# A change to a kernel

A Trainium2 kernel in Tile for eight cores. Each change is traced through the code before it is run; then its result is given, and at the end why.

## The inputs

From the reference program:

~~~python
kernel_name = 'mk_xattn_ffn_d1_seqx_r8_776fa1'
_drawn_inputs = setup_float32
def setup_float32(seed: int=0):
    np.random.seed(seed)
    _w = jnp.asarray
    def _rec_inputs():
        import jax
        import jax.numpy as jnp
        _rk = jax.random.key(0)
        x = 7.22e-05 + 1 * jax.random.normal(jax.random.fold_in(_rk, 1), (16, 128, 256), jnp.float32)
        _lenS = 128 - jax.random.randint(jax.random.fold_in(_rk, 7), (16,), 0, max(1, 128 // 4) + 1, jnp.int32)
        _lenS2 = 128 - jax.random.randint(jax.random.fold_in(_rk, 8), (16,), 0, max(1, 128 // 4) + 1, jnp.int32)
        _ctx_512P = jax.random.normal(jax.random.fold_in(_rk, 11), (16, 16, 64), jnp.float32)
        _ctx_512c = jax.random.dirichlet(jax.random.fold_in(_rk, 511), 0.3 * jnp.ones((16,), jnp.float32), (16, 128))
        _ctx_512t = jnp.einsum('bsk,bkd->bsd', _ctx_512c, _ctx_512P)
        _ctx_512t = _ctx_512t * jax.lax.rsqrt(jnp.mean(jnp.square(_ctx_512t)) + 1e-12) * 0.953939
        ctx_512 = -0.000514642 + 1.00011 * (_ctx_512t + 0.3 * jax.random.normal(jax.random.fold_in(_rk, 611), (16, 128, 64), jnp.float32))
        return (x, ctx_512)
    x, ctx_512 = _rec_inputs()
    def _L0_xattn_setup():
        import jax, jax.numpy as jnp
        import numpy as np
        import math
        NUM_Q_HEADS = 32
        NUM_KV_HEADS = 8
        key = jax.random.key(0)
        k1, k2, k3 = jax.random.split(key, 3)
        B, S, E = (2, 256, 256)
        kv_E = NUM_KV_HEADS * (E // NUM_Q_HEADS)
        q = jax.random.normal(k1, (B, S, E), dtype=jnp.float32)
        k = jax.random.normal(k2, (B, S, kv_E), dtype=jnp.float32)
        v = jax.random.normal(k3, (B, S, kv_E), dtype=jnp.float32)
        return {'q': q, 'k': k, 'v': v}
    _L0_xattn_all = _L0_xattn_setup()
    _L0_xattn_in = {k: v for k, v in _L0_xattn_all.items() if k in ()}
    del _L0_xattn_all
    def _L0_ffn_setup():
        import jax, jax.numpy as jnp
        import numpy as np
        NUM_ACT = 2
        key = jax.random.key(0)
        k1, k2, k3, k4, k5 = jax.random.split(key, 5)
        B, S, D, I, E = (4, 64, 256, 512, 8)
        x = jax.random.normal(k1, (B, S, D), dtype=jnp.float32)
        gate_w = jax.random.normal(k2, (E, D), dtype=jnp.float32) * 0.02
        w1 = jax.random.normal(k3, (E, I, D), dtype=jnp.float32) * 0.02
        w2 = jax.random.normal(k4, (E, D, I), dtype=jnp.float32) * 0.02
        w3 = jax.random.normal(k5, (E, I, D), dtype=jnp.float32) * 0.02
        return {'x': x, 'gate_w': gate_w, 'w1': w1, 'w2': w2, 'w3': w3}
    _L0_ffn_all = _L0_ffn_setup()
    _L0_ffn_in = {k: v for k, v in _L0_ffn_all.items() if k in ('gate_w', 'w1', 'w2', 'w3')}
    del _L0_ffn_all
    return {'x': x, 'ctx_512': ctx_512, 'L0_ffn_gate_w': _L0_ffn_in['gate_w'], 'L0_ffn_w1': _L0_ffn_in['w1'], 'L0_ffn_w2': _L0_ffn_in['w2'], 'L0_ffn_w3': _L0_ffn_in['w3']}
def setup_float32(seed=0):
    import zlib
    import numpy as np
    out = dict(_drawn_inputs(seed))
    spreads = {}
    factors = {'L0_ffn_gate_w': 5.254, 'L0_ffn_w1': 4.615, 'L0_ffn_w2': 4.568, 'L0_ffn_w3': 4.567}
    for name, (base, spread) in spreads.items():
        noise = np.random.default_rng([zlib.crc32(name.encode()), seed]).standard_normal(out[name].shape)
        drawn = base * np.exp(spread * noise) if base else spread * noise
        out[name] = jnp.asarray(drawn.astype(out[name].dtype))
    for name, factor in factors.items():
        out[name] = (out[name] * factor).astype(out[name].dtype)
    return out
def setup_inputs():
    return {k: jnp.asarray(v).astype(jnp.bfloat16) for k, v in setup_float32(0).items()}
~~~

## The kernel

This version passes the check below.

~~~python
import numpy as np
import ml_dtypes
from concourse import bass, mybir
AF = mybir.ActivationFunctionType
OP = mybir.AluOpType
AX = mybir.AxisListType
F32 = mybir.dt.float32
F16 = mybir.dt.float16
I32 = mybir.dt.int32
BF = mybir.dt.bfloat16
PSUM = bass.MemoryType.PSUM
R8 = ("core_a", "core_b", "hbm")
SCALE = float(1.0 / np.sqrt(8.0))
K2MAX = 198.0
def input_shard_spec():
    return {
        "x": (R8, None, None),
        "ctx_512": (R8, None, None),
        "L0_ffn_w1": (R8, None, None),
        "L0_ffn_w2": (R8, None, None),
        "L0_ffn_w3": (R8, None, None),
    }
def slow_path(tc, S):
    nc = tc.nc
    V, A, T, G = nc.vector, nc.scalar, nc.tensor, nc.gpsimd
    xs, cs, idf, gT, wall = S["xs"], S["cs"], S["idf"], S["gT"], S["wall"]
    with tc.tile_pool(name="sl", bufs=1) as sl, tc.tile_pool(name="sps", bufs=1, space=PSUM) as sp:
        q = sl.tile([128, 2, 256], F32, name="sq")
        kf = sl.tile([128, 2, 64], F32, name="skf")
        o = sl.tile([128, 2, 256], F32, name="so")
        mv = sl.tile([128, 2, 2], F32, name="smv")
        st = sl.tile([128, 6], F32, name="sst")
        r = sl.tile([128, 2], F32, name="sr")
        x1 = sl.tile([128, 2, 256], F32, name="sx1")
        xT = sl.tile([128, 2, 2, 128], BF, name="sxT")
        xT32 = sl.tile([128, 2, 2, 128], F32, name="sxT32")
        gt = sl.tile([128, 2, 8], F32, name="sgt")
        def ln(dst, src):
            for b in range(2):
                V.bn_stats(st[:], src[:, b, :])
                V.bn_aggr(mv[:, b, :], st[:])
            V.tensor_scalar(r[:], mv[:, :, 1], 1e-5, None, OP.add)
            for b in range(2):
                G.tensor_tensor(r[:, b:b + 1], r[:, b:b + 1], S["mh"], OP.pow)
            for b in range(2):
                V.tensor_scalar(dst[:, b, :], src[:, b, :], mv[:, b, 0:1], r[:, b:b + 1], OP.subtract, OP.mult)
        ln(q, xs)
        V.tensor_copy(kf[:], cs[:])
        qt = sl.tile([8, 5, 128], F32, name="sqt")
        mx = sl.tile([128, 4], F32, name="smx")
        pe = sl.tile([128, 4, 128], F32, name="spe")
        pt = sl.tile([128, 4, 128], F32, name="spt")
        sm = sl.tile([128, 4], F32, name="ssm")
        xk = sl.tile([128, 40], F32, name="sxk")
        ov = sl.tile([128, 32], F32, name="sov")
        ps5 = sp.tile([8, 4, 128], F32, name="sps5")
        ps6 = sp.tile([8, 128], F32, name="sps6")
        pss = sp.tile([128, 4, 128], F32, name="spss")
        pso = sp.tile([128, 4, 8], F32, name="spso")
        for b in range(2):
            with tc.For_i(0, 8, 1) as kh:
                V.tensor_copy(xk[:, 0:32], q[:, b, bass.ds(kh * 32, 32)])
                V.tensor_copy(xk[:, 32:40], kf[:, b, bass.ds(kh * 8, 8)])
                for g in range(4):
                    T.transpose(ps5[:, g, :], xk[:, g * 8:g * 8 + 8], idf)
                T.transpose(ps6[:], xk[:, 32:40], idf)
                V.tensor_copy(qt[:, 0:4, :], ps5[:])
                V.tensor_copy(qt[:, 4, :], ps6[:])
                for g in range(4):
                    T.matmul(pss[:, g, :], qt[:, g, :], qt[:, 4, :], start=True, stop=True)
                V.reduce_max(mx[:], pss[:], axis=AX.X)
                V.tensor_tensor(pe[:], pss[:], mx[:].unsqueeze(2).to_broadcast([128, 4, 128]), OP.subtract)
                A.activation(pe[:], pe[:], AF.Exp, scale=SCALE)
                V.reduce_sum(sm[:], pe[:], axis=AX.X)
                V.reciprocal(sm[:], sm[:])
                for g in range(4):
                    T.transpose(pss[:, g, :], pe[:, g, :], idf)
                V.tensor_copy(pt[:], pss[:])
                for g in range(4):
                    T.matmul(pso[:, g, :], pt[:, g, :], xk[:, 32:40], start=True, stop=True)
                V.tensor_tensor(ov[:].rearrange("p (g d) -> p g d", d=8), pso[:],
                                sm[:].unsqueeze(2).to_broadcast([128, 4, 8]), OP.mult)
                V.tensor_copy(o[:, b, bass.ds(kh * 32, 32)], ov[:])
        V.tensor_tensor(x1[:], o[:], xs[:], OP.add)
        ln(q, x1)
        tp = sp.tile([128, 2, 128], F32, name="stp")
        lg = sp.tile([128, 8], F32, name="slg")
        m8 = sl.tile([128, 8], F32, name="sm8")
        ex = sl.tile([128, 8], F32, name="sex")
        dn = sl.tile([128, 1], F32, name="sdn")
        for b in range(2):
            for k in range(2):
                T.transpose(tp[:, k, :], q[:, b, k * 128:(k + 1) * 128], idf)
            V.tensor_copy(xT32[:, :, b, :], tp[:])
            V.tensor_copy(xT[:, :, b, :], tp[:])
            for k in range(2):
                T.matmul(lg[:], xT32[:, k, b, :], gT[:, k, :], start=(k == 0), stop=(k == 1))
            V.max(m8[:], lg[:])
            V.tensor_scalar(ex[:], lg[:], m8[:, 0:1], None, OP.subtract)
            A.activation(ex[:], ex[:], AF.Exp)
            V.scalar_tensor_tensor(gt[:, b, :], lg[:], m8[:, 1:2], ex[:], OP.is_ge, OP.mult)
            V.reduce_sum(dn[:], gt[:, b, :], axis=AX.X)
            V.reciprocal(dn[:], dn[:])
            V.tensor_scalar(gt[:, b, :], gt[:, b, :], dn[:], None, OP.mult)
        we = sl.tile([128, 4, 768], BF, name="swe")
        ge = sl.tile([128, 2], F32, name="sge")
        s1 = sl.tile([128, 256], BF, name="ss1")
        hT = sl.tile([128, 4, 256], BF, name="shT")
        h13 = sp.tile([128, 2, 256], F32, name="sh13")
        yp = sp.tile([128, 2, 256], F32, name="syp")
        with tc.For_i(0, 8, 1) as e:
            for c in range(4):
                V.tensor_copy(we[:, c, :], wall[c][:, bass.ds(e, 1), :].rearrange("p o f -> p (o f)"))
            V.tensor_copy(ge[:], gt[:, :, bass.ds(e, 1)].rearrange("p b o -> p (b o)"))
            for c in range(4):
                for j in range(2):
                    for k in range(2):
                        T.matmul(h13[:, j, :], we[:, c, (j * 2 + k) * 128:(j * 2 + k + 1) * 128],
                                 xT[:, k].rearrange("p b t -> p (b t)"), start=(k == 0), stop=(k == 1))
                A.activation(s1[:], h13[:, 0, :], AF.Silu)
                V.tensor_tensor(hT[:, c, :], h13[:, 1, :], s1[:], OP.mult)
            for b in range(2):
                for c in range(4):
                    T.matmul(yp[:, b, :], hT[:, c, b * 128:(b + 1) * 128], we[:, c, 512:768], start=(c == 0), stop=(c == 3))
                V.scalar_tensor_tensor(x1[:, b, :], yp[:, b, :], ge[:, b:b + 1], x1[:, b, :], OP.mult, OP.add)
        V.tensor_copy(S["x1"][:], x1[:])
        for h in range(2):
            V.memset(S["xg"][h][:], 0.0)
        for t in S["zero"]:
            V.memset(t[:], 0.0)
        V.memset(S["mk1"][:], 1.0)
        A.activation(s1[:, 0:1], mv[:, 0, 0:1], AF.Silu)
def kernel(tc, ins, outs):
    nc = tc.nc
    x, ctx, gate = ins["x"], ins["ctx_512"], ins["L0_ffn_gate_w"]
    w1, w2, w3 = ins["L0_ffn_w1"], ins["L0_ffn_w2"], ins["L0_ffn_w3"]
    out = outs[0]
    V, A, T, G = nc.vector, nc.scalar, nc.tensor, nc.gpsimd
    ET = mybir.EngineType
    eye = np.eye(128, dtype=np.float32)
    up = np.triu(np.ones((128, 128), np.float32))
    one = np.ones((128, 128), np.float32)
    iot = np.tile(np.arange(1, 129, dtype=np.float32)[None], (128, 1))
    gm = np.zeros((128, 4), np.float32)
    for p in range(128):
        gm[p, (p // 8) % 4] = 1.0
    ca_d = nc.inline_tensor(eye.astype(np.float16), name="c_a")
    cs_d = nc.inline_tensor(np.concatenate([gm, np.full((128, 1), -0.5, np.float32), np.full((128, 1), np.e, np.float32), eye[:, 0:8]], 1).copy(), name="c_s")
    cb_d = nc.inline_tensor(np.concatenate([eye, up, one, iot], 1).astype(ml_dtypes.bfloat16), name="c_b")
    cf_d = nc.inline_tensor(eye.copy(), name="c_f")
    with tc.tile_pool(name="sb", bufs=1) as sb, tc.tile_pool(name="wk", bufs=2) as wk:
        cs = sb.tile([128, 2, 64], BF, name="cs")
        nc.scalar.dma_start(out=cs[:], in_=ctx.rearrange("b p d -> p b d"))
        xs = sb.tile([128, 2, 256], BF, name="xs")
        nc.sync.dma_start(out=xs[:], in_=x.rearrange("b p d -> p b d"))
        cm4 = sb.tile([128, 14], F32, name="cm4")
        nc.scalar.dma_start(out=cm4[:], in_=cs_d[:])
        idh = sb.tile([128, 128], F16, name="idh")
        nc.sync.dma_start(out=idh[:], in_=ca_d[:])
        gw = sb.tile([8, 256], BF, name="gw")
        nc.sync.dma_start(out=gw[:], in_=gate[:, :])
        w1n = sb.tile([128, 4, 256], BF, name="w1n")
        w3n = sb.tile([128, 4, 256], BF, name="w3n")
        w2n = sb.tile([128, 2, 512], BF, name="w2n")
        cb = sb.tile([128, 512], BF, name="cb")
        cf = sb.tile([128, 128], F32, name="cf")
        nc.sync.dma_start(out=cb[:], in_=cb_d[:])
        nc.gpsimd.dma_start(out=w1n[:], in_=w1.rearrange("e (c p) d -> p (e c) d", p=128))
        nc.sync.dma_start(out=w3n[:], in_=w3.rearrange("e (c p) d -> p (e c) d", p=128))
        nc.gpsimd.dma_start(out=w2n[:], in_=w2.rearrange("e (c p) i -> p (e c) i", p=128))
        nc.sync.dma_start(out=cf[:], in_=cf_d[:])
        idb, upt, ones, iota = cb[:, 0:128], cb[:, 128:256], cb[:, 256:384], cb[:, 384:512]
        idf, mh, ebase, id8 = cf[:], cm4[:, 4:5], cm4[:, 5:6], cm4[0:8, 6:14]
        wmine = [sb.tile([128, 768], BF, name=f"wmine{c}") for c in range(4)]
        wall = [sb.tile([128, 8, 768], BF, name=f"wall{c}") for c in range(4)]
        qT = [sb.tile([128, 2, 128], F16, name=f"qT{b}") for b in range(2)]
        kpad = [sb.tile([128, 4, 2, 128], F16, name=f"kpad{b}") for b in range(2)]
        va = sb.tile([128, 2, 8, 9], BF, name="va")
        gT = sb.tile([128, 2, 8], F32, name="gT")
        x1 = sb.tile([128, 2, 256], F32, name="x1")
        xn = [sb.tile([128, 256], BF, name=f"xn{b}") for b in range(2)]
        mk = [sb.tile([128, 8], BF, name=f"mk{b}") for b in range(2)]
        gb = [sb.tile([128, 8], BF, name=f"gb{b}") for b in range(2)]
        P = [sb.tile([128, 8, 128], BF, name=f"P{b}") for b in range(2)]
        ST = [sb.tile([128, 8, 128], BF, name=f"ST{b}") for b in range(2)]
        xg = [sb.tile([128, 2, 512], BF, name=f"xg{h}") for h in range(2)]
        gsl = sb.tile([128, 8], F32, name="gsl")
        ob = [sb.tile([128, 256], BF, name=f"ob{b}") for b in range(2)]
        flag = sb.tile([1, 1], I32, name="flag")
        warm = sb.tile([128, 512], BF, name="warm")
        lgh = [sb.tile([128, 8], F32, name=f"lgh{b}") for b in range(2)]
        m8 = [sb.tile([128, 8], F32, name=f"m8{b}") for b in range(2)]
        r2 = [sb.tile([128, 1], F32, name=f"r2{b}") for b in range(2)]
        mv2 = [sb.tile([128, 2], F32, name=f"mv2{b}") for b in range(2)]
        st2 = [sb.tile([128, 2, 6], F32, name=f"st2{b}") for b in range(2)]
        kmx = sb.tile([1, 1], F32, name="kmx")
        V.memset(warm[:], 0.0)
        G.memset(va[:], 1.0)
        def gates(b):
            d = wk.tile([128, 1], F32, name="gd")
            ed = wk.tile([128, 1], F32, name="ged")
            g1 = wk.tile([128, 1], F32, name="gg1")
            g2 = wk.tile([128, 1], F32, name="gg2")
            t = wk.tile([128, 8], F32, name="gt")
            V.tensor_scalar(d[:], m8[b][:, 1:2], m8[b][:, 0:1], r2[b][:], OP.subtract, OP.mult)
            G.tensor_tensor(ed[:], ebase, d[:], OP.pow)
            V.tensor_scalar(g1[:], ed[:], 1.0, None, OP.add)
            V.reciprocal(g1[:], g1[:])
            V.tensor_tensor(g2[:], ed[:], g1[:], OP.mult)
            V.tensor_tensor(g1[:], g1[:], g2[:], OP.subtract)
            V.tensor_scalar(t[:], lgh[b][:], m8[b][:, 0:1], g1[:], OP.is_ge, OP.mult)
            V.scalar_tensor_tensor(gb[b][:], mk[b][:], g2[:], t[:], OP.mult, OP.add)
        with tc.tile_pool(name="ps_tr", bufs=2, space=PSUM) as ptr, \
             tc.tile_pool(name="ps_sc", bufs=2, space=PSUM) as psc, \
             tc.tile_pool(name="ps_av", bufs=2, space=PSUM) as pav, \
             tc.collective(replica_groups=[list(range(8))], shared_outs=[w[:] for w in wall], sems=4) as cc, \
             tc.manual_schedule(engines={ET.PE, ET.Activation, ET.DVE, ET.Pool}):
            nc.scalar.preload_act_table(AF.Exp)
            wps = psc.tile([128, 2, 512], F32, name="sc")
            for i in range(6):
                T.matmul(wps[:, 0, :], warm[:, 0:128], warm[:], start=True, stop=True)
            def w_tr(c):
                tp = ptr.tile([128, 768], BF, name="tr")
                for wi, wn in ((0, w1n), (1, w3n)):
                    for k in range(2):
                        T.transpose(tp[:, (wi * 2 + k) * 128:(wi * 2 + k + 1) * 128], wn[:, c, k * 128:(k + 1) * 128], idb)
                for k in range(2):
                    T.transpose(tp[:, 512 + k * 128:640 + k * 128], w2n[:, k, c * 128:(c + 1) * 128], idb)
                return tp
            def w_send(c, tp, eng):
                (A.copy if eng is A else V.tensor_copy)(wmine[c][:], tp[:])
                return cc.remote_dma_broadcast_einops(wall[c][:], wmine[c][:], remote_sem=cc.sems[c], repeat="R p f -> S p R f")
            csr = cs[:].rearrange("p b (k d) -> p b k d", d=8)
            kd = [wk.tile([128, 8, 4, 8], F16, name="kd") for b in range(2)]
            mv = [wk.tile([128, 2], F32, name="mv") for b in range(2)]
            rs1 = [wk.tile([128, 1], F32, name="rs1") for b in range(2)]
            kps, qps = {}, {}
            def kdup(b):
                V.tensor_copy(kd[b][:], csr[:, b].unsqueeze(2).to_broadcast([128, 8, 4, 8]))
            def ktr(b):
                kps[b] = ptr.tile([128, 2, 128], F16, name="tr")
                for hf in range(2):
                    T.transpose(kps[b][:, hf, :], kd[b][:, hf * 4:(hf + 1) * 4, :, :].rearrange("p k s d -> p (k s d)"), idh[:])
                if b == 0:
                    for g in range(2, 4):
                        A.activation(kpad[b][:, g], kps[b][:], AF.Copy, scale=cm4[:, g:g + 1])
            def kmul(b):
                for g in range(4):
                    if b or g < 2:
                        V.tensor_scalar(kpad[b][:, g], kps[b][:], cm4[:, g:g + 1], None, OP.mult)
            def qtr(b):
                qps = ptr.tile([128, 2, 128], F16, name="tr")
                V.tensor_scalar(q[b][:], xs[:, b, :], mv[b][:, 0:1], rs1[b][:], OP.subtract, OP.mult)
                for hf in range(2):
                    T.transpose(qps[:, hf, :], q[b][:, hf * 128:(hf + 1) * 128], idh[:])
                (V.tensor_copy if b else A.copy)(qT[b][:], qps[:])
            scs, pts, opss = {}, {}, {}
            def qk(i):
                b, hf, rp = i // 4, (i // 2) % 2, i % 2
                sc = scs[i] = psc.tile([128, 2, 512], F32, name="sc")
                for g in range(4):
                    for rr in range(2):
                        r = rp * 2 + rr
                        T.matmul(sc[:, rr, g * 128:(g + 1) * 128],
                                 kpad[b][32 * r:32 * r + 32, g, hf, :],
                                 qT[b][32 * r:32 * r + 32, hf, :],
                                 start=True, stop=True, tile_position=(32 * r, 0))
            def ex(i):
                pts[i] = wk.tile([128, 2, 512], BF, name="pT")
                A.activation(pts[i][:], scs[i][:], AF.Exp, scale=SCALE)
            def av(i):
                b, hf, rp = i // 4, (i // 2) % 2, i % 2
                if rp == 0:
                    opss[i // 2] = pav.tile([128, 17, 9], F32, name="ops")
                ops = opss[i // 2]
                for rr in range(2):
                    kh = rp * 2 + rr
                    for g in range(4):
                        T.matmul(ops[:, kh * 4 + g, :], pts[i][:, rr, g * 128:(g + 1) * 128], va[:, b, hf * 4 + kh, :], start=True, stop=True)
            xts = {}
            def half_a(h):
                b, hf = h // 2, h % 2
                ops = opss[h]
                rs = wk.tile([128, 16], F32, name="rs")
                V.reciprocal(rs[:], ops[:, 0:16, 8])
                o = wk.tile([128, 16, 8], F32, name="o")
                V.tensor_tensor(o[:], ops[:, 0:16, 0:8], rs[:].unsqueeze(2).to_broadcast([128, 16, 8]), OP.mult)
                xh = x1[:, b, hf * 128:(hf + 1) * 128]
                V.tensor_tensor(xh, o[:].rearrange("p h d -> p (h d)"), xs[:, b, hf * 128:(hf + 1) * 128], OP.add)
                V.bn_stats(st2[b][:, hf, :], xh)
            def half_t(h, copy):
                b, hf = h // 2, h % 2
                xps = ptr.tile([128, 128], F32, name="tr")
                T.transpose(xps[:], x1[:, b, hf * 128:(hf + 1) * 128], idf)
                xts[h] = wk.tile([128, 128], F32, name="xT")
                copy(xts[h][:], xps[:])
            def half_l(h):
                b, hf = h // 2, h % 2
                lg = opss[h][:, 16, 0:8]
                T.matmul(lg, xts[h][:], gT[:, hf, :], start=True, stop=True)
                if hf == 0:
                    V.tensor_copy(lgh[b][:], lg)
                else:
                    V.tensor_tensor(lgh[b][:], lgh[b][:], lg, OP.add)
            def ln2(b):
                ve2 = wk.tile([128, 1], F32, name="ve2")
                V.bn_aggr(mv2[b][:], st2[b][:].rearrange("p h s -> p (h s)"))
                V.tensor_scalar(ve2[:], mv2[b][:, 1:2], 1e-5, None, OP.add)
                G.tensor_tensor(r2[b][:], ve2[:], mh, OP.pow)
                G.tensor_scalar(xn[b][:], x1[:, b, :], mv2[b][:, 0:1], r2[b][:], OP.subtract, OP.mult)
            def top2(b):
                V.max(m8[b][:], lgh[b][:])
                V.tensor_scalar(mk[b][:], lgh[b][:], m8[b][:, 1:2], None, OP.is_ge)
            pos = {}
            def cums(b):
                cps = ptr.tile([128, 8], F32, name="tr")
                if b:
                    T.matmul(cps[:], ones, mk[0][:], start=True, stop=False)
                T.matmul(cps[:], upt, mk[b][:], start=(b == 0), stop=True)
                pos[b] = wk.tile([128, 8], F32, name="pos")
                V.tensor_tensor(pos[b][:], cps[:], mk[b][:], OP.mult)
            def hot(b, es):
                for e in es:
                    V.tensor_scalar(P[b][:, e, :], iota, pos[b][:, e:e + 1], None, OP.is_equal)
            def gather(hf, gx, bs):
                for k in range(2):
                    for b in bs:
                        T.matmul(gx[:, k, :], xn[b][:, k * 128:(k + 1) * 128],
                                 P[b][:, hf * 4:(hf + 1) * 4, :].rearrange("p e s -> p (e s)"), start=(b == 0), stop=(b == 1))
            st = [wk.tile([128, 6], F32, name="st") for b in range(2)]
            ve = [wk.tile([128, 1], F32, name="ve") for b in range(2)]
            q = [wk.tile([128, 256], F16, name="q") for b in range(2)]
            V.bn_stats(st[0][:], xs[:, 0, :])
            V.bn_aggr(mv[0][:], st[0][:])
            V.tensor_scalar(ve[0][:], mv[0][:, 1:2], 1e-5, None, OP.add)
            G.tensor_tensor(rs1[0][:], ve[0][:], mh, OP.pow)
            kdup(0)
            kdup(1)
            ktr(0)
            V.bn_stats(st[1][:], xs[:, 1, :])
            ktr(1)
            qtr(0)
            kmul(0)
            V.bn_aggr(mv[1][:], st[1][:])
            V.tensor_scalar(ve[1][:], mv[1][:, 1:2], 1e-5, None, OP.add)
            G.tensor_tensor(rs1[1][:], ve[1][:], mh, OP.pow)
            qk(0)
            ex(0)
            qk(1)
            ex(1)
            kmul(1)
            G.tensor_copy(va[:, :, :, 0:8], csr)
            ks = wk.tile([128, 128], F32, name="ks")
            G.tensor_tensor(ks[:], cs[:].rearrange("p b f -> p (b f)"), cs[:].rearrange("p b f -> p (b f)"), OP.mult)
            qtr(1)
            gmn = wk.tile([8, 1], F32, name="gmn")
            gwc = wk.tile([8, 256], F32, name="gwc")
            V.reduce_sum(gmn[:], gw[:], axis=AX.X)
            V.tensor_scalar(gmn[:], gmn[:], 1.0 / 256, None, OP.mult)
            V.tensor_scalar(gwc[:], gw[:], gmn[:], None, OP.subtract)
            qk(2)
            ex(2)
            av(0)
            tp0 = w_tr(0)
            qk(3)
            ex(3)
            av(1)
            inc = w_send(0, tp0, V)
            half_a(0)
            qk(4)
            ex(4)
            av(2)
            gps = ptr.tile([128, 2, 8], F32, name="tr")
            for k in range(2):
                T.transpose(gps[:, k, :], gwc[:, k * 128:(k + 1) * 128], id8)
            V.tensor_copy(gT[:], gps[:])
            half_t(0, V.tensor_copy)
            tp1 = w_tr(1)
            qk(5)
            ex(5)
            half_l(0)
            av(3)
            w_send(1, tp1, V)
            half_a(1)
            qk(6)
            ex(6)
            av(4)
            half_t(1, V.tensor_copy)
            ln2(0)
            kr = wk.tile([128, 16], F32, name="kr")
            km = wk.tile([128, 1], F32, name="km")
            V.reduce_sum(kr[:], ks[:].rearrange("p (k d) -> p k d", d=8), axis=AX.X)
            V.reduce_max(km[:], kr[:], axis=AX.X)
            qk(7)
            ex(7)
            half_l(1)
            av(5)
            kp = ptr.tile([1, 128], F32, name="tr")
            T.transpose(kp[:], km[:], idf)
            top2(0)
            half_a(2)
            V.reduce_max(kmx[:], kp[:], axis=AX.X)
            av(6)
            cums(0)
            half_t(2, V.tensor_copy)
            hot(0, range(0, 4))
            av(7)
            half_l(2)
            half_a(3)
            tp2 = w_tr(2)
            w_send(2, tp2, A)
            half_t(3, A.copy)
            nc.scalar.preload_act_table(AF.Silu)
            ln2(1)
            hot(0, range(4, 8))
            half_l(3)
            top2(1)
            tp3 = w_tr(3)
            cums(1)
            gx0 = psc.tile([128, 2, 512], F32, name="sc")
            gx1 = psc.tile([128, 2, 512], F32, name="sc")
            hot(1, range(0, 8))
            w_send(3, tp3, A)
            cnt = ptr.tile([128, 8], F32, name="tr")
            for b in range(2):
                T.matmul(cnt[:], ones, mk[b][:], start=(b == 0), stop=(b == 1))
            gather(0, gx0, range(2))
            gather(1, gx1, range(2))
            cm = wk.tile([1, 1], F32, name="cm")
            V.reduce_max(cm[:], cnt[0:1, :], axis=AX.X)
            V.tensor_scalar(cm[:], cm[:], 128.5, None, OP.is_gt)
            V.scalar_tensor_tensor(flag[:], kmx[:], K2MAX, cm[:], OP.is_gt, OP.add)
            A.copy(xg[0][:, 0, :], gx0[:, 0, :])
            V.tensor_copy(xg[0][:, 1, :], gx0[:, 1, :])
            A.copy(xg[1][:, 0, :], gx1[:, 0, :])
            V.tensor_copy(xg[1][:, 1, :], gx1[:, 1, :])
            for c in range(4):
                cc.wait_inc(cc.sems[c], inc, acquire=[wall[c][:]])
            slow = nc.values_load(flag[:], min_val=0, max_val=2)
        with tc.If(slow != 0):
            slow_path(tc, dict(xs=xs, cs=cs, idf=idf, mh=mh, gT=gT, wall=wall, x1=x1, xg=xg,
                              zero=[lgh[1], m8[1], r2[1], gb[0]], mk1=mk[1]))
        with tc.tile_pool(name="ps_h", bufs=4, space=PSUM) as ph, \
             tc.tile_pool(name="ps_y", bufs=1, space=PSUM) as py:
            ypt = [py.tile([128, 2, 256], F32, name=f"y{i}") for i in range(4)]
            gates(0)
            gates(1)
            def up_unit(c, hf):
                h1 = ph.tile([128, 4, 128], F32, name="h")
                h3 = ph.tile([128, 4, 128], F32, name="h")
                for j in range(4):
                    e = hf * 4 + j
                    for hh, o0 in ((h1, 0), (h3, 256)):
                        for k in range(2):
                            T.matmul(hh[:, j, :], wall[c][:, e, o0 + k * 128:o0 + (k + 1) * 128],
                                     xg[hf][:, k, j * 128:(j + 1) * 128], start=(k == 0), stop=(k == 1))
                s1 = wk.tile([128, 4, 128], BF, name="s1")
                A.activation(s1[:], h1[:], AF.Silu)
                hT = wk.tile([128, 4, 128], BF, name="hT")
                V.tensor_tensor(hT[:], h3[:], s1[:], OP.mult)
                return c, hf, hT
            def down_unit(c, hf, hT):
                for j in range(4):
                    e = hf * 4 + j
                    T.matmul(ypt[e // 2][:, e % 2, :], hT[:, j, :], wall[c][:, e, 512:768],
                             start=(c == 0 and e % 2 == 0), stop=(c == 3 and e % 2 == 1))
            prev = None
            for c in range(4):
                for hf in range(2):
                    cur = up_unit(c, hf)
                    if prev:
                        down_unit(*prev)
                    prev = cur
                if c == 1:
                    for b in range(2):
                        tp = ph.tile([128, 8, 128], BF, name="h")
                        for e in range(8):
                            T.transpose(tp[:, e, :], P[b][:, e, :], idb)
                        V.tensor_copy(ST[b][:], tp[:])
                    gsp = ph.tile([128, 8], F32, name="h")
                    for e in range(8):
                        for b in range(2):
                            T.matmul(gsp[:, e:e + 1], P[b][:, e, :], gb[b][:, e:e + 1], start=(b == 0), stop=(b == 1))
                    V.tensor_copy(gsl[:], gsp[:])
            down_unit(*prev)
            ysb = [sb.tile([128, 256], BF, name=f"ysb{e}") for e in range(8)]
            for e in range(8):
                if e % 2:
                    V.tensor_scalar(ysb[e][:], ypt[e // 2][:, e % 2, :], gsl[:, e:e + 1], None, OP.mult)
                else:
                    A.activation(ysb[e][:], ypt[e // 2][:, e % 2, :], AF.Copy, scale=gsl[:, e:e + 1])
            fin = [ph.tile([128, 256], F32, name="h") for b in range(2)]
            every = [sb.tile([128, 8, 256], BF, name=f"every{b}") for b in range(2)]
            for hf in range(2):
                for b in range(2):
                    for e in range(hf * 4, hf * 4 + 4):
                        T.matmul(fin[b][:], ST[b][:, e, :], ysb[e][:], start=(e == 0), stop=(e == 7))
            with tc.collective(replica_groups=[list(range(8))], shared_outs=[t[:] for t in every], sems=2) as cc:
                for b in range(2):
                    V.tensor_tensor(ob[b][:], fin[b][:], x1[:, b, :], OP.add)
                    inc = cc.remote_dma_broadcast_einops(every[b][:], ob[b][:], remote_sem=cc.sems[b], repeat="R p f -> S p R f")
                for b in range(2):
                    cc.wait_inc(cc.sems[b], inc, acquire=[every[b][:]])
            ov = out.rearrange("(r b) p d -> p r b d", b=2)
            nc.sync.dma_start(out=ov[:, :, 0, :], in_=every[0][:])
            nc.scalar.dma_start(out=ov[:, :, 1, :], in_=every[1][:])
~~~

## The check

Each version is built for the chip and then run in the instruction-level simulator with its race detector on. The run must end, and the outputs must be finite and agree with the reference within bounds. A version can fail by a data race, a semaphore race, a deadlock, NaN or inf, wrong values, a read of memory that it has not written, or a refusal by the build. The simulator fills memory that was never written with NaN and refuses most reads of bytes that still belong to an earlier tile. Tile gives a tile its slot at its first write; tiles of one tag take their slots in the order in which the code first writes them, while other ready work may be reordered; a deadlock over slots is found when the kernel is built. The race detector takes semaphore waits and drains, with what follows from them, as order. Queue order serves between TensorE's matmuls and transposes, except in the row-tile case below; on another engine it does not order a compute instruction's write after an earlier compute instruction's read, whatever the distance. It also counts as data races, when nothing orders them, two engines on one PSUM bank and 32-partition quadrant, reads included; two matmuls from different row tiles of one tiling mode into one bank and quadrant; and two Pool instructions in which different Q7 cores both read or both write the same 16 partitions, the cores being counted from each operand's start partition. A wait on an engine's compute instruction covers its earlier compute instructions. Most reads of SBUF or PSUM bytes last written under another tensor's name are refused, padding included.

## Change 1, to the kernel above

~~~diff
--- before.py
+++ after.py
@@ -217,7 +217,7 @@
              tc.manual_schedule(engines={ET.PE, ET.Activation, ET.DVE, ET.Pool}):
             nc.scalar.preload_act_table(AF.Exp)
             wps = psc.tile([128, 2, 512], F32, name="sc")
-            for i in range(6):
+            for i in range(7):
                 T.matmul(wps[:, 0, :], warm[:, 0:128], warm[:], start=True, stop=True)
             def w_tr(c):
                 tp = ptr.tile([128, 768], BF, name="tr")
@@ -249,8 +249,8 @@
                     if b or g < 2:
                         V.tensor_scalar(kpad[b][:, g], kps[b][:], cm4[:, g:g + 1], None, OP.mult)
             def qtr(b):
-                qps = ptr.tile([128, 2, 128], F16, name="tr")
-                V.tensor_scalar(q[b][:], xs[:, b, :], mv[b][:, 0:1], rs1[b][:], OP.subtract, OP.mult)
+                qps = pav.tile([128, 2, 128], F16, name="ops")
+                (G if b else V).tensor_scalar(q[b][:], xs[:, b, :], mv[b][:, 0:1], rs1[b][:], OP.subtract, OP.mult)
                 for hf in range(2):
                     T.transpose(qps[:, hf, :], q[b][:, hf * 128:(hf + 1) * 128], idh[:])
                 (V.tensor_copy if b else A.copy)(qT[b][:], qps[:])
@@ -258,6 +258,7 @@
             def qk(i):
                 b, hf, rp = i // 4, (i // 2) % 2, i % 2
                 sc = scs[i] = psc.tile([128, 2, 512], F32, name="sc")
+                T.matmul(sc[:, 0, :], warm[:, 0:128], warm[:], start=True, stop=True)
                 for g in range(4):
                     for rr in range(2):
                         r = rp * 2 + rr
@@ -268,11 +269,13 @@
             def ex(i):
                 pts[i] = wk.tile([128, 2, 512], BF, name="pT")
                 A.activation(pts[i][:], scs[i][:], AF.Exp, scale=SCALE)
+            def o9(h):
+                return opss[h][:, 0:144].rearrange("p (h d) -> p h d", d=9)
             def av(i):
                 b, hf, rp = i // 4, (i // 2) % 2, i % 2
                 if rp == 0:
-                    opss[i // 2] = pav.tile([128, 17, 9], F32, name="ops")
-                ops = opss[i // 2]
+                    opss[i // 2] = pav.tile([128, 512], F32, name="ops")
+                ops = o9(i // 2)
                 for rr in range(2):
                     kh = rp * 2 + rr
                     for g in range(4):
@@ -280,7 +283,7 @@
             xts = {}
             def half_a(h):
                 b, hf = h // 2, h % 2
-                ops = opss[h]
+                ops = o9(h)
                 rs = wk.tile([128, 16], F32, name="rs")
                 V.reciprocal(rs[:], ops[:, 0:16, 8])
                 o = wk.tile([128, 16, 8], F32, name="o")
@@ -290,14 +293,15 @@
                 V.bn_stats(st2[b][:, hf, :], xh)
             def half_t(h, copy):
                 b, hf = h // 2, h % 2
-                xps = ptr.tile([128, 128], F32, name="tr")
-                T.transpose(xps[:], x1[:, b, hf * 128:(hf + 1) * 128], idf)
+                xps = opss[h][:, 160:288]
+                T.transpose(xps, x1[:, b, hf * 128:(hf + 1) * 128], idf)
                 xts[h] = wk.tile([128, 128], F32, name="xT")
-                copy(xts[h][:], xps[:])
+                copy(xts[h][:], xps)
             def half_l(h):
+                T.matmul(opss[h][:, 144:152], xts[h][:], gT[:, h % 2, :], start=True, stop=True)
+            def half_s(h):
                 b, hf = h // 2, h % 2
-                lg = opss[h][:, 16, 0:8]
-                T.matmul(lg, xts[h][:], gT[:, hf, :], start=True, stop=True)
+                lg = opss[h][:, 144:152]
                 if hf == 0:
                     V.tensor_copy(lgh[b][:], lg)
                 else:
@@ -313,15 +317,16 @@
                 V.tensor_scalar(mk[b][:], lgh[b][:], m8[b][:, 1:2], None, OP.is_ge)
             pos = {}
             def cums(b):
-                cps = ptr.tile([128, 8], F32, name="tr")
+                cps = opss[2 * b + 1][:, 288:296]
                 if b:
-                    T.matmul(cps[:], ones, mk[0][:], start=True, stop=False)
-                T.matmul(cps[:], upt, mk[b][:], start=(b == 0), stop=True)
-                pos[b] = wk.tile([128, 8], F32, name="pos")
-                V.tensor_tensor(pos[b][:], cps[:], mk[b][:], OP.mult)
-            def hot(b, es):
-                for e in es:
-                    V.tensor_scalar(P[b][:, e, :], iota, pos[b][:, e:e + 1], None, OP.is_equal)
+                    T.matmul(cps, ones, mk[0][:], start=True, stop=False)
+                T.matmul(cps, upt, mk[b][:], start=(b == 0), stop=True)
+                pos[b] = wk.tile([128, 8], BF, name="pos")
+                V.tensor_tensor(pos[b][:], cps, mk[b][:], OP.mult)
+            def hot(b, e0, e1):
+                n = e1 - e0
+                V.tensor_tensor(P[b][:, e0:e1, :], iota.unsqueeze(1).to_broadcast([128, n, 128]),
+                                pos[b][:, e0:e1].unsqueeze(2).to_broadcast([128, n, 128]), OP.is_equal)
             def gather(hf, gx, bs):
                 for k in range(2):
                     for b in bs:
@@ -344,20 +349,19 @@
             V.bn_aggr(mv[1][:], st[1][:])
             V.tensor_scalar(ve[1][:], mv[1][:, 1:2], 1e-5, None, OP.add)
             G.tensor_tensor(rs1[1][:], ve[1][:], mh, OP.pow)
+            gmn = wk.tile([8, 1], F32, name="gmn")
+            gwc = wk.tile([8, 256], F32, name="gwc")
+            A.activation(gwc[:], gw[:], AF.Copy, scale=1.0 / 256, accum_out=gmn[:])
             qk(0)
             ex(0)
             qk(1)
             ex(1)
             kmul(1)
             G.tensor_copy(va[:, :, :, 0:8], csr)
+            qtr(1)
             ks = wk.tile([128, 128], F32, name="ks")
             G.tensor_tensor(ks[:], cs[:].rearrange("p b f -> p (b f)"), cs[:].rearrange("p b f -> p (b f)"), OP.mult)
-            qtr(1)
-            gmn = wk.tile([8, 1], F32, name="gmn")
-            gwc = wk.tile([8, 256], F32, name="gwc")
-            V.reduce_sum(gmn[:], gw[:], axis=AX.X)
-            V.tensor_scalar(gmn[:], gmn[:], 1.0 / 256, None, OP.mult)
-            V.tensor_scalar(gwc[:], gw[:], gmn[:], None, OP.subtract)
+            G.tensor_scalar(gwc[:], gw[:], gmn[:], None, OP.subtract)
             qk(2)
             ex(2)
             av(0)
@@ -373,15 +377,16 @@
             gps = ptr.tile([128, 2, 8], F32, name="tr")
             for k in range(2):
                 T.transpose(gps[:, k, :], gwc[:, k * 128:(k + 1) * 128], id8)
+            half_t(0, V.tensor_copy)
             V.tensor_copy(gT[:], gps[:])
-            half_t(0, V.tensor_copy)
             tp1 = w_tr(1)
             qk(5)
             ex(5)
+            av(3)
             half_l(0)
-            av(3)
+            half_a(1)
             w_send(1, tp1, V)
-            half_a(1)
+            half_s(0)
             qk(6)
             ex(6)
             av(4)
@@ -397,29 +402,32 @@
             av(5)
             kp = ptr.tile([1, 128], F32, name="tr")
             T.transpose(kp[:], km[:], idf)
+            half_s(1)
             top2(0)
             half_a(2)
             V.reduce_max(kmx[:], kp[:], axis=AX.X)
             av(6)
             cums(0)
             half_t(2, V.tensor_copy)
-            hot(0, range(0, 4))
+            tp2 = w_tr(2)
             av(7)
             half_l(2)
             half_a(3)
-            tp2 = w_tr(2)
+            half_s(2)
             w_send(2, tp2, A)
             half_t(3, A.copy)
             nc.scalar.preload_act_table(AF.Silu)
             ln2(1)
-            hot(0, range(4, 8))
+            hot(0, 0, 8)
             half_l(3)
+            half_s(3)
             top2(1)
             tp3 = w_tr(3)
             cums(1)
             gx0 = psc.tile([128, 2, 512], F32, name="sc")
             gx1 = psc.tile([128, 2, 512], F32, name="sc")
-            hot(1, range(0, 8))
+            hot(1, 0, 4)
+            hot(1, 4, 8)
             w_send(3, tp3, A)
             cnt = ptr.tile([128, 8], F32, name="tr")
             for b in range(2):
~~~

### Trace

1. The hunks in order.
 - Warm-up loop: 6 to 7 matmuls into `wps` (`ps_sc`).
 - `qtr`: `qps` moves from `ptr` tag "tr" to `pav` tag "ops"; for b=1 the normalisation moves to Pool.
 - `qk`: one extra full-array matmul into `sc[:, 0, :]`.
 - `o9`, `av`, `half_a`: "ops" becomes `[128, 512]` F32, and columns 0:144 are viewed as 16×9.
 - `half_t`, `half_l`, `half_s`: the x transpose goes to columns 160:288 and the logits to 144:152 of `opss[h]`; the DVE read of the logits is split off into `half_s`.
 - `cums`: its output goes to `opss[2 * b + 1][:, 288:296]`, and `pos` becomes BF.
 - `hot`: one broadcast `tensor_tensor` per range of experts.
 - Gate centring: an ACT `accum_out` plus a Pool subtract replace three DVE instructions; `qtr(1)` moves ahead of `ks`.
 - Call order: `half_t(0)`, `av(3)`, `half_a(1)`, `half_s(..)`, `w_tr(2)` and the `hot` calls move.

2. Warm-up and `qk`. The seventh matmul repeats a write with `start=True, stop=True`. In `qk` the added `T.matmul(sc[:, 0, :], warm[:, 0:128], warm[:], start=True, stop=True)` uses all 128 rows and 512 columns, which is one bank. Next, for `rr=0`, come four 32-row matmuls at columns 0:128 up to 384:512 of that bank. Can zeros survive? No: each has `start=True`, and together they cover all 512 columns. Can two row tiles of one mode collide? Bank 0 of one `sc` receives only `r = rp*2` in 32-row mode, and the warm matmul is in full-array mode, so queue order serves. The next user of the slot comes after `ex(i)` has read it.

3. `qtr(1)` on Pool. `q[1]` and `xs` are in SBUF, and the scalars `mv[1][:, 0:1]` and `rs1[1]` are SBUF F32, written before the call. No PSUM operand is given to Pool. All operands start at partition 0, so each Q7 core keeps to its own partitions. Legal.

4. Gate centring. `A.activation(gwc[:], gw[:], AF.Copy, scale=1.0 / 256, accum_out=gmn[:])` writes gw/256 and accumulates its sum, which is the row mean. The Trainium skill states that the accumulator output adds the fp32 results along the free dimension. `gmn` is F32. Then `G.tensor_scalar(gwc[:], gw[:], gmn[:], None, OP.subtract)` overwrites `gwc` with gw minus mean, the same value as before. `gw` has long been loaded. The transposes into `gps` come later in the code. Closed.

5. Is BF `pos` exact? `cps*mk` is an integer of at most 256 over two blocks of 128 tokens, and bf16 holds every integer up to 256. `iota` is bf16 1..128. A count above 128 sets `flag` anyway. `hot` compares `iota` over `[128, n, 128]` with `pos` broadcast along the last dimension, which yields the same one-hot `P[b][:, e, :]`. The values hold.

6. Columns of the merged bank: 0:144 attention, 144:152 logits, 160:288 transpose, 288:296 cumulative counts. They are disjoint, and 512 F32 is exactly one 2 KiB bank. Does a `start` inside the bank break an open group? Only `cums(1)` accumulates over two matmuls, and nothing is issued on PE between those two. The other writes are single `start=True, stop=True` groups or transposes. Clearing bits leaves the data. Accesses by two engines to the same bank fall within one tile, which Tile serialises. No wrong values here.

7. Slots of tag "tr", two buffers, first writes in order: `kps[0]`, `kps[1]`, `tp0`, `gps`, `tp1`, `kp`, `tp2`, `tp3`, `cnt`. `tp0` waits for `kps[0]` (the ACT copies and `kmul(0)`, earlier). `gps` waits for `kps[1]` (`kmul(1)`, earlier). `tp1` waits for `tp0` (`w_send(0)`, earlier). `kp` waits for `gps` (the `gT` copy, earlier). `tp2` waits for `tp1` (`w_send(1)`, earlier). `tp3` waits for `kp` (the `kmx` reduction, earlier). `cnt` waits for `tp2` (`w_send(2, tp2, A)`, earlier). Every release precedes its claimant in the code.

8. Slots of tag "ops". The line `tc.tile_pool(name="ps_av", bufs=2, space=PSUM) as pav` is untouched. First writes in order: `qps(0)` slot 0, `qps(1)` slot 1, `opss[0]` at `av(0)` slot 0, `opss[1]` at `av(2)` slot 1, `opss[2]` at `av(4)` slot 0, `opss[3]` at `av(6)` slot 1.
 - `av(0)` needs `qps(0)` released: `A.copy` into `qT[0]`, earlier.
 - `av(2)` needs `qps(1)` released: `V.tensor_copy` into `qT[1]`, earlier.
 - `av(4)` needs `opss[0]` released. Its accessors are `av(0)`, `av(1)`, `half_a(0)`, `half_t(0)`, `half_l(0)` and `half_s(0)`. The last stands before `qk(6)`, so before `av(4)`. No `cums` uses index 0.
 - `av(6)` needs `opss[1]` released. Its accessors are `av(2)`, `av(3)`, `half_a(1)`, `half_t(1)`, `half_l(1)`, `half_s(1)`, and then `cums(0)`, since `opss[2 * b + 1]` with b=0 is `opss[1]`.

9. Where does `cums(0)` stand? The printed order is `half_s(1)`, `top2(0)`, `half_a(2)`, `V.reduce_max(kmx[:], ...)`, `av(6)`, `cums(0)`. In `av(6)`, i=6 gives rp=0, so `opss[3] = pav.tile([128, 512], F32, name="ops")` is made there and first written by its matmuls. At that moment slot 0 holds `opss[2]`, whose `av(5)` is done but whose `half_t(2)`, `half_l(2)` and `half_s(2)` are still to come. Slot 1 holds `opss[1]`, still to be written by `T.matmul(cps, upt, mk[b][:], ...)` and read by the `V.tensor_tensor` into `pos[0]`. Both slots are occupied.

10. Can the two be exchanged? A tile's release depends on all its accessors, so the slot of `opss[1]` is not free until `pos[0]` has been formed. The matmul of `cums(0)` is on PE, behind the matmuls of `av(6)`, also on PE. The block runs under `tc.manual_schedule(engines={ET.PE, ET.Activation, ET.DVE, ET.Pool})`, which names PE as an engine whose order is the written one. So `av(6)` waits for a slot that only a later PE instruction can free: a cycle. Data dependence alone would let `cums(0)` run first, since it needs only `mk[0]` from `top2(0)`, but the manual order puts it second. Before the change, `cums` took a "tr" tile and `opss[1]` was finished at `half_l(1)`, so the same position of `av(6)` was harmless.

11. Does the other slot rescue it? `opss[2]` is still used by `half_t(2)` through `half_s(2)`, all after `av(6)`. No. For b=1, `cums(1)` uses `opss[3]`, after which no "ops" tile is claimed, so that half is sound.

12. Remaining places. `xT` has two buffers: `half_t(2)` follows `half_l(0)`, and `half_t(3)` follows `half_l(1)`. `half_s(3)` precedes `top2(1)`, so `lgh[1]` is complete. `half_l(0)` follows the `gT` copy. PSUM is 2+4+2 = 8 banks as before, since one "ops" tile fills one bank. No further fault appears.

13. Weighing: arithmetic, operand legality and bank use close. The fault is the lifetime of `opss[1]`, extended past the first write of `opss[3]` by `cums(0)` in a two-slot tag with PE in written order. It does not depend on timing, and a slot cycle is found when the kernel is built. The one reservation is that `manual_schedule` is read from its name and its engine list. The forecast is a deadlock over slots.

Verdict before the run: it deadlocks (chance of passing: 4 in 100).

### Result

The version deadlocked.

~~~text
concourse.bass_interp.DeadlockException: Deadlock detected!
Tile ops_452 (needed by I-453, InstMatmult from kernel.py::282) is waiting for a slot of tag 'ops' (without tag= or offset=, a tile's tag is its name) of pool 'ps_av' (bufs=2); all of that tag's slots are held by ops_333, ops_398.
If the tiles on a line above must be live at the same time, raise bufs= for their tag or give some of them another tag.
Core 0, ins I-454, InstMatmult from kernel.py::282 deadlocked waiting for instruction I-453, InstMatmult from kernel.py::282 to start in instruction I-454
Core 0, ins I-455, InstMatmult from kernel.py::282 deadlocked waiting for instruction I-453, InstMatmult from kernel.py::282 to start in instruction I-455
Core 0, ins I-457, InstMatmult from kernel.py::282 deadlocked waiting for instruction I-454, InstMatmult from kernels/tile_own_8
~~~

## Trying a fix

Steps 8 to 10 found this fault: `ops_452`, needed by I-453, is the tile of `av(6)`; `ops_333` and `ops_398` are `opss[1]` and `opss[2]`, held in `ps_av` with `bufs=2`. `cums(0)` must use a tile that outlives `av(6)` anyway: `opss[2]`.

~~~diff
--- before.py
+++ after.py
@@ -318,5 +318,5 @@
             pos = {}
             def cums(b):
-                cps = opss[2 * b + 1][:, 288:296]
+                cps = opss[2 + b][:, 288:296]
                 if b:
                     T.matmul(cps, ones, mk[0][:], start=True, stop=False)
~~~

`opss[1]` now ends at `half_s(1)`, ahead of `av(6)`, while `cums(1)` still uses `opss[3]`. Columns 288:296 of `opss[2]` are free, and `half_a(2)` precedes `cums(0)`, so no accumulation group is broken and no bank is added. The new order between `cums(0)` and `half_t(2)` runs forward. The remaining risk is a fault that the deadlock hid, such as one in the full-array matmul of `qk` or the broadcast in `hot`; it looks small. Chance of passing: 86 in 100.

The patched version passed the check.

The run confirms that `opss[1]` no longer blocks `av(6)`; the patched version was not run on a chip. The patch cures the fault and keeps the merged bank. It adds two waits within one bank: `cums(0)` now waits for the reads of `half_a(2)`, and `half_t(2)` for the read into `pos[0]`. The words "must use a tile that outlives `av(6)` anyway: `opss[2]`" are too strict. The kernel before the change used a "tr" tile, and by the code `cums(0)` could also stand ahead of `av(6)` and keep `opss[1]`, since it needs only `mk[0]`; that order was not run.

## Why change 1 failed

The rule, from the message and the section on the check: a tile gets its slot at its first write, and a held slot is free only after the last use of its tile. A use that stands behind the waiting write on an engine kept in written order can never free it.

Before the change `cums` wrote a separate "tr" tile, so the last use of `opss[1]` came before `av(6)`.

On a chip. The build stops while the instructions are being ordered, so no program exists and nothing reaches a chip.

The trace in hindsight. Steps 8 to 10 decided it: the list of first writes, `cums(0)` after `av(6)`, and PE in written order. Step 11 rightly excludes the other slot. The reservation in step 13 about `manual_schedule` is settled as far as PE is concerned: the matmul did not yield its place.

The remark in step 10 that "`opss[1]` was finished at `half_l(1)`, so the same position of `av(6)` was harmless" is about the first kernel, where `half_l` also reads the logits, and it holds.

The slot lists of steps 7 and 8 and the 2+4+2 banks of step 12 agree with the code. The trace named no second fault, and the patched version shows none in this check.

To carry over. When a scratch result is folded into a tile of a rotating tag, list all uses of that tile anew. Check that none of them stands behind the first write of the tile that needs its slot on an engine kept in written order, or waits for that write in another way.
